# A change to a kernel

A Trainium2 kernel in Tile for eight cores. Each change is traced through the code before it is run; then its result is given, and at the end why.

## The inputs

From the reference program:

~~~python
kernel_name = 'mk_early_fusion_d1_tok_img768_r4_5a510f'
~~~

The reference program's inputs, by name, type and shape, before any split over the cores:

~~~text
x: bfloat16 [32, 3, 96, 96]
txt: bfloat16 [32, 77, 192]
L0_tok_offset_w: bfloat16 [512, 3, 16, 16]
L0_tok_offset_b: bfloat16 [512]
L0_tok_dconv_w: bfloat16 [192, 3, 16, 16]
L0_tok_bn_gamma: bfloat16 [192]
L0_tok_bn_beta: bfloat16 [192]
L0_attn_W_qkv: bfloat16 [192, 576]
L0_attn_b_qkv: bfloat16 [576]
L0_ffn_slots: bfloat16 [64, 192]
L0_ffn_scale: bfloat16 [64]
L0_ffn_fc1_weight: bfloat16 [64, 192, 768]
L0_ffn_fc1_bias: bfloat16 [64, 768]
L0_ffn_fc2_weight: bfloat16 [64, 768, 192]
L0_ffn_fc2_bias: bfloat16 [64, 192]
L0_ffn_norm_weight: bfloat16 [192]
~~~

## The kernel

This version passes the check below.

~~~python
import numpy as np
import ml_dtypes
import concourse.bass as bass
from concourse import mybir
from concourse.libnrt import PhysicalAddress
from concourse.replica_groups import get_dma_mask_from_physical, logical_to_physical_core_id
BF = mybir.dt.bfloat16
F32 = mybir.dt.float32
I32 = mybir.dt.int32
ACT = mybir.ActivationFunctionType
ALU = mybir.AluOpType
AX = mybir.AxisListType
ENG = mybir.EngineType
GROUPS = [list(range(8))]
CORES = ("core_a", "core_b", "hbm")
NB = 4
R = 2
XP = 100
TXT = 77
WP = 96
IMG = 36
T = IMG + TXT
D = 192
D1 = D + 1
EPS = 1e-5
LOGEXP = "natural_log_exp_and_others"
GELU = "gelu_and_others"
def input_shard_spec():
    return {
        "x": (CORES, None, None, None),
        "txt": (CORES, None, None),
        "L0_ffn_fc1_weight": (CORES, None, None),
        "L0_ffn_fc1_bias": (CORES, None),
        "L0_ffn_fc2_weight": (CORES, None, None),
        "L0_ffn_fc2_bias": (CORES, None),
    }
C_ID, C_SEL, C_NSEL, C_MASK, C_PERM = 0, 128, 224, 320, 320 + T
C_END = C_PERM + T + 1
def _constants():
    real = np.array([(i % 6) * 6 + 2 * (i // 6 % 3) + i // 18 for i in range(IMG)] + list(range(IMG, T)))
    t, s = real[:, None], real[None, :]
    mask = np.where(s >= t, np.float32(0.99) ** np.maximum(s - t, 0).astype(np.float32), 0.0) / np.sqrt(np.float32(D))
    c = np.zeros((128, C_END), dtype=np.float32)
    c[:, :128] = np.eye(128)
    c[:T, C_MASK:C_MASK + T] = mask
    for b in range(NB):
        for ho in range(6):
            for q in range(4):
                c[b * 24 + ho * 4 + q, C_SEL + q * 24 + ho * 4 + b] = 1.0
    c[:, C_NSEL:C_NSEL + 96] = -c[:, C_SEL:C_SEL + 96]
    c[np.arange(T), C_PERM + real] = 1.0
    return c.astype(ml_dtypes.bfloat16)
def kernel(tc, ins, outs):
    nc = tc.nc
    V, S, P, G = nc.vector, nc.scalar, nc.tensor, nc.gpsimd
    out = outs[0]
    x, txt = ins["x"], ins["txt"]
    consts_d = nc.inline_tensor(_constants(), name="consts")
    with tc.tile_pool(name="sb", bufs=1) as sb, \
            tc.tile_pool(name="wk", bufs=4) as wk, \
            tc.tile_pool(name="ps", bufs=1, space=bass.MemoryType.PSUM) as ps, \
            tc.tile_pool(name="hbm", bufs=1, space=bass.MemoryType.DRAM) as hbm, \
            tc.manual_schedule(engines={ENG.Activation, ENG.DVE, ENG.PE, ENG.SP, ENG.Pool}):
        def bank(n=512, dt=F32, parts=128, name="t"):
            return ps.tile([parts, n], dt, name=name, tag="t", bufs=3)
        def one(tag, n=512, parts=128):
            return ps.tile([parts, n], F32, name=tag, tag=tag)
        st = sb.tile([WP, 3, 768], BF, name="st")
        V.memset(st[:, :, 0:192], 0.0)
        V.memset(st[:, 2:3, 576:768], 0.0)
        G.memset(st[:, 0:2, 576:768], 0.0)
        zt = sb.tile([128, 512], BF, name="zt")
        V.memset(zt[:], 0.0)
        cst = sb.tile([128, C_END], BF, name="cst")
        ow = sb.tile([128, 4, 768], BF, name="ow")
        owd = [ins["L0_tok_offset_w"][i * 256:(i + 1) * 256].rearrange("(q o) c h w -> o q (c h w)", q=2) for i in range(2)]
        nc.sync.dma_start(out=ow[:, 0:2, :], in_=owd[0])
        nc.scalar.dma_start(out=cst[:, 0:C_NSEL], in_=consts_d[:, 0:C_NSEL])
        ident = cst[:, 0:128]
        mask = cst[:T, C_MASK:C_MASK + T]
        sel = cst[:WP, C_SEL:C_SEL + 96]
        nsel = cst[:WP, C_NSEL:C_NSEL + 96]
        perm = cst[:T, C_PERM:C_PERM + T + 1]
        for b in range(NB):
            eng = (nc.sync, nc.scalar)[b % 2]
            p0 = b * 24
            xb = x[b].rearrange("c h w -> c (h w)")
            src = bass.AP(tensor=xb.tensor, offset=xb[0:1, 2 * 96:2 * 96 + 1].offset, ap=[[384, 22], [9216, 3], [1, 768]])
            eng.dma_start(out=st[p0 + 1:p0 + 23], in_=src)
        xe = x.rearrange("b c h w -> b c (h w)")
        G.dma_start(out=st[0:WP:24, :, 192:768], in_=xe[:, :, 0:576])
        G.dma_start(out=st[23:WP:24, :, 0:576], in_=xe[:, :, 90 * 96:96 * 96])
        nc.sync.dma_start(out=ow[:, 2:4, :], in_=owd[1])
        S.preload_act_table_set(LOGEXP)
        owT = sb.tile([97, 8, 512], BF, name="owT")
        nc.sync.dma_start(out=cst[:, C_NSEL:], in_=consts_d[:, C_NSEL:])
        nc.sync.dma_start(out=owT[96:97, 0, :], in_=ins["L0_tok_offset_b"].rearrange("(a n) -> a n", a=1))
        ofz = sb.tile([128, 4, 6, WP], BF, name="ofz")
        G.memset(ofz[:], 0.0)
        txs = sb.tile([TXT, NB, D], BF, name="txs")
        nc.sync.dma_start(out=txs[:], in_=txt.rearrange("b t d -> t b d"))
        dw = sb.tile([96, 2, 768], BF, name="dw")
        nc.sync.dma_start(out=dw[:], in_=ins["L0_tok_dconv_w"].rearrange("(h o) c y x -> o h (c y x)", h=2))
        wq = sb.tile([97, 2, 577], BF, name="wq")
        G.memset(wq[96:97, 1, :], 0.0)
        nc.sync.dma_start(out=wq[:96, :, 0:576], in_=ins["L0_attn_W_qkv"].rearrange("(h p) n -> p h n", h=2))
        nc.sync.dma_start(out=wq[96:97, 0, 0:576], in_=ins["L0_attn_b_qkv"].rearrange("(a n) -> a n", a=1))
        htok = sb.tile([T, NB, D1], BF, name="htok")
        gb = sb.tile([96, 2, 2], BF, name="gb")
        nc.sync.dma_start(out=gb[:, 0, :], in_=ins["L0_tok_bn_gamma"].rearrange("(h p) -> p h", h=2))
        nc.sync.dma_start(out=gb[:, 1, :], in_=ins["L0_tok_bn_beta"].rearrange("(h p) -> p h", h=2))
        nw = sb.tile([T, D], BF, name="nw")
        nc.sync.dma_start(out=nw[:], in_=ins["L0_ffn_norm_weight"].rearrange("(a n) -> a n", a=1).to_broadcast([T, D]))
        b2 = sb.tile([8, D], BF, name="b2")
        nc.sync.dma_start(out=b2[:], in_=ins["L0_ffn_fc2_bias"][:, :])
        w1 = sb.tile([97, 8, 2, 768], BF, name="w1")
        w2 = sb.tile([128, 8, 6, D], BF, name="w2")
        nc.sync.dma_start(out=w1[96:97, :, 0, :], in_=ins["L0_ffn_fc1_bias"].rearrange("(a s) n -> a s n", a=1))
        for s in range(8):
            nc.sync.dma_start(out=w1[:96, s], in_=ins["L0_ffn_fc1_weight"][s].rearrange("(h p) o -> p h o", h=2))
        for s in range(8):
            nc.sync.dma_start(out=w2[:, s], in_=ins["L0_ffn_fc2_weight"][s].rearrange("(j p) o -> p j o", j=6))
        epsv = sb.tile([128, 10], F32, name="epsv")
        eps_at = {}
        def const(val):
            if val not in eps_at:
                eps_at[val] = len(eps_at)
                V.memset(epsv[:, eps_at[val]:eps_at[val] + 1], val)
            return eps_at[val]
        SQ = float(np.sqrt(192.0))
        for val in (0.0, -1.0, EPS, EPS * EPS / (1 + EPS), D * EPS, float(np.log(SQ)), -float(np.log(SQ)), 1e-30):
            const(val)
        def rsqrt(dst, src, eps, np_, gain=1.0):
            i, g = const(eps), const(0.0 if gain == 1.0 else float(np.log(gain)))
            S.activation(dst, src, ACT.Ln, bias=epsv[:np_, i:i + 1])
            S.activation(dst, dst, ACT.Exp, scale=-0.5, bias=epsv[:np_, g:g + 1])
        def keep_warm(n, cols=512, tag="sacc0"):
            w = one(tag) if tag else bank()
            for _ in range(n):
                P.matmul(w[:, 0:cols], zt[:, 0:128], zt[:, 0:cols], start=True, stop=True, skip_group_check=True)
        ones = sb.tile([T, 128], BF, name="ones")
        V.memset(ones[:], 1.0)
        onef = sb.tile([128, 1], F32, name="onef")
        V.memset(onef[:], 1.0)
        XD = sb.tile([WP, 8, 3, XP], BF, name="XD")
        YD = sb.tile([WP, 7, 3, XP], BF, name="YD")
        XY = sb.tile([WP, 7, 3, XP], BF, name="XY")
        for t_ in (XD, YD):
            f = t_[:].rearrange("p r c w -> p (r c) w")
            V.memset(f[:, :, 0:R], 0.0)
            V.memset(f[:, :, R + 95:XP], 0.0)
        xT = sb.tile([97, 6, 2, 4, 24], BF, name="xT")
        G.memset(xT[96:97, :, 0, 0, :], 1.0)
        slots = sb.tile([64, D], BF, name="slots")
        G.dma_start(out=slots[:], in_=ins["L0_ffn_slots"][:, :])
        sscale = sb.tile([64, 1], BF, name="sscale")
        G.dma_start(out=sscale[:], in_=ins["L0_ffn_scale"].rearrange("(s a) -> s a", a=1))
        dwr = sb.tile([96, 2, 832], BF, name="dwr")
        V.memset(dwr[:, :, 0:64], 0.0)
        xh = sb.tile([97, 2, NB, T], BF, name="xh")
        V.memset(xh[96:97, 0], 1.0)
        yr = sb.tile([97, 8, 2, 8, NB], BF, name="yr")
        V.memset(yr[96:97, :, 0], 1.0)
        wT = sb.tile([128, 16, D], BF, name="wT")
        V.memset(wT[:, 8:16], 0.0)
        qT = sb.tile([96, 2, NB, T], BF, name="qT")
        kT = sb.tile([96, 2, NB, T], BF, name="kT")
        s1 = sb.tile([TXT, 2, NB], F32, name="s1")
        g1 = sb.tile([TXT, NB], F32, name="g1")
        junk = sb.tile([T, D], BF, name="junk")
        xt1 = sb.tile([TXT, NB, D], BF, name="xt1")
        ssq = sb.tile([64, 1], F32, name="ssq")
        sj = sb.tile([64, D], BF, name="sj")
        sl = sb.tile([64, D], BF, name="sl")
        slT = sb.tile([96, 2, 64], BF, name="slT")
        nm = sb.tile([TXT, NB], F32, name="nm")
        wm = sb.tile([97, 2], F32, name="wm")
        b2T = sb.tile([128, 2, 8], BF, name="b2T")
        nws = sb.tile([T, D], BF, name="nws")
        def conv_weights():
            for h in range(2):
                G.tensor_copy(dwr[:, h, 64:].rearrange("o (y c x) -> o y c x", c=3, y=16),
                              dw[:, h].rearrange("o (c y x) -> o y c x", c=3, y=16))
            starts = [64 + q * 192 for q in range(4)] + [128 + q * 192 for q in range(4)] + [j * 192 for j in range(5)]
            pts = []
            for k0, k1 in ((0, 5), (5, 8), (8, 13)):
                pts.append(bank(1024, BF))
                for k in range(k0, k1):
                    n = min(128, 832 - starts[k])
                    for h in range(2):
                        o0 = (k - k0) * 192 + h * 96
                        P.transpose(pts[-1][:n, o0:o0 + 96], dwr[:, h, starts[k]:starts[k] + n], ident[:96, :96])
            return pts
        def conv_weights_out(pts):
            wTf = wT[:].rearrange("p k o -> p (k o)")
            S.copy(wTf[:, 0:960], pts[0][:, 0:960])
            S.copy(wTf[:, 960:1536], pts[1][:, 0:576])
            S.copy(wTf[0:64, 1536:2304], pts[2][0:64, 192:960])
            S.copy(wTf[64:128, 2304:3072], pts[2][64:128, 0:768])
        def text_sum(b):
            S.activation(junk[:TXT], txs[:, b], ACT.Copy, accum_out=s1[:, 0, b:b + 1])
        def text_centre():
            S.mul(nm[:], s1[:, 0], -1.0 / D)
            for b in range(NB):
                S.activation(txc[:, b, 0:D], txs[:, b], ACT.Identity, bias=nm[:, b:b + 1])
            for b in range(NB):
                S.activation(junk[:TXT], txc[:, b, 0:D], ACT.Square, accum_out=s1[:, 1, b:b + 1])
            S.mul(txc[:, :, D], nm[:], -1.0)
            nc.sync.dma_start(out=htok[IMG:T], in_=txc[:])
        def text_rstd():
            rsqrt(g1[:], s1[:, 1], D * EPS, TXT, SQ)
        def text_norm():
            for b in range(NB):
                S.mul(xt1[:, b], txc[:, b, 0:D], g1[:, b:b + 1])
            S.activation(sl[:], slots[:], ACT.Copy, scale=ssq[:])
            S.mul(nws[:], nw[:], float((1.0 + EPS) ** -0.5))
        def centre_v():
            wv = wq[:, :, 384:576]
            V.tensor_reduce(wm[:], wv, axis=AX.X, op=ALU.add)
            V.tensor_scalar(wm[:], wm[:], 1.0 / D, None, op0=ALU.mult)
            V.tensor_sub(wv, wv, wm[:].unsqueeze(2).to_broadcast([97, 2, D]))
            V.tensor_copy(wq[:, :, 576], wm[:])
        def text_transpose():
            pt = bank(1024, BF)
            for h in range(2):
                for b in range(NB):
                    o0 = (h * NB + b) * 78
                    P.transpose(pt[:96, o0:o0 + TXT], xt1[:, b, h * 96:(h + 1) * 96], ident[:TXT, :TXT])
            pu = bank(1024, BF)
            for h in range(2):
                P.transpose(pu[:96, h * 64:h * 64 + 64], sl[:, h * 96:(h + 1) * 96], ident[:64, :64])
            P.transpose(pu[:, 128:136], b2[:, 0:128], ident[:8, :8])
            P.transpose(pu[:, 136:144], b2[:, 64:192], ident[:8, :8])
            return pt, pu
        def text_out(pt, pu):
            S.copy(xh[:96, :, :, IMG:T], pt[:96, 0:8 * 78].rearrange("p (h b t) -> p h b t", h=2, b=NB)[:, :, :, 0:TXT])
            S.copy(slT[:].rearrange("p h s -> p (h s)"), pu[:96, 0:128])
            S.copy(b2T[:].rearrange("p i s -> p (i s)"), pu[:, 128:144])
        def text_qk(which):
            dst = (qT, kT)[which]
            pqs = []
            for h in range(2):
                pqs.append(one(("off0", "sacc2")[h], NB * TXT, 96) if which else bank(NB * TXT, parts=96))
                for c in range(2):
                    kk = 97 - c
                    o0 = which * D + h * 96
                    P.matmul(pqs[h][:], wq[:kk, c, o0:o0 + 96], xh[:kk, c, :, IMG:T], start=c == 0, stop=c == 1)
            def out_copy(copy):
                for h in range(2):
                    copy(dst[:, h, :, IMG:T], pqs[h][:].rearrange("p (b t) -> p b t", b=NB))
            return out_copy
        keep_warm(5, tag=None)
        owr = sb.tile([128, 4, 768], BF, name="owr", tag="owr")
        owp = {}
        def transpose_weights(o):
            V.tensor_copy(owr[:, o].rearrange("o (y c x) -> o y c x", c=3, y=16),
                          ow[:, o].rearrange("o (c y x) -> o y c x", c=3, y=16))
            owp[o] = bank(1024, BF) if o > 1 else ps.tile([128, 1024], BF, name="owp%d" % o, tag="off%d" % o)
            for k in range(8):
                P.transpose(owp[o][:96, k * 128:(k + 1) * 128], owr[:, o, k * 96:(k + 1) * 96], ident)
        def offset_weights(o):
            (V.tensor_copy if o % 2 else S.copy)(owT[:96, :, o * 128:(o + 1) * 128],
                                                 owp[o][:96, :].rearrange("p (k o) -> p k o", k=8))
        for o in range(2):
            transpose_weights(o)
        def spread(t4):
            return t4[:].rearrange("p w h (y c x) -> p (h y) c w x", y=2, c=3)
        def win(t, r0, c0):
            return t[:, r0:r0 + 4, :, c0:c0 + 96].rearrange("p y c (w x) -> p y c w x", w=6)
        xacc = [one("sacc%d" % i) for i in range(3)]
        def patches_out(pr):
            flat = pr[:].rearrange("p w h n -> p (w h n)")
            for i in range(12):
                n = min(128, 1152 - i * 96)
                o0 = (i % 4) * 96
                P.matmul(xacc[i // 4][:n, o0:o0 + 96], flat[:, i * 96:i * 96 + n], sel, start=True, stop=True,
                         skip_group_check=True)
        sacc = []
        def accumulate(pr, first, last, m, blocks=range(9)):
            flat = pr[:].rearrange("p w h n -> p (w h n)")
            for i in blocks:
                o0 = (i % 5) * 96
                P.matmul(sacc[i // 5][:, o0:o0 + 96], flat[:, i * 128:(i + 1) * 128], m,
                         start=first and i % 5 == 0, stop=last, skip_group_check=True)
        pr0 = sb.tile([WP, 6, 2, 96], BF, name="pr0")
        str_ = st[:].rearrange("p c (r w x) -> p r c w x", r=8, w=6)
        stv = st[:].rearrange("p c (r w) -> p c r w", r=8)
        offset_weights(0)
        G.tensor_sub(YD[:, :, :, R:R + 96].rearrange("p r c w -> p c r w"), stv[:, :, 1:8], stv[:, :, 0:7])
        for k in range(4):
            V.tensor_copy(spread(pr0)[:, k], str_[:, R + k])
        offset_weights(1)
        patches_out(pr0)
        keep_warm(2, tag=None)
        for i in (1, 0, 2):
            (V.tensor_copy if i == 1 else S.copy)(
                xT[:96, 2 * i:2 * i + 2].rearrange("p a b c d -> p (a b c d)"), xacc[i][:96, 0:384])
        offp = []
        d = sb.tile([WP, 2, 384], BF, name="d")
        def offsets_out(qo, first=True, last=True):
            for wo in range(6):
                i = (qo * 6 + wo) * WP
                n = min(128, 24 * WP - i)
                P.matmul(offp[wo // 4][:n, (wo % 4) * 128:(wo % 4 + 1) * 128],
                         ofz[:].rearrange("p a w n -> p (a w n)")[:, i:i + n], ident,
                         start=first and qo == 0 and wo % 4 == 0, stop=last and qo == 3, skip_group_check=True)
        def offsets_in(qo):
            pt = bank(144)
            k = 0
            for q in range(4):
                for kh in range(2):
                    kk = 97 if k == 0 else 96
                    P.matmul(pt[:], owT[:kk, k, qo * 128:(qo + 1) * 128], xT[:kk, :, kh, q, :],
                             start=k == 0, stop=k == 7)
                    k += 1
            return (ofz[:, qo].rearrange("p w (b h q) -> p w h b q", b=4, h=6)[:, :, :, :, qo],
                    pt[:].rearrange("p (w h b) -> p w h b", w=6, h=6))
        taken = offsets_in(0)
        S.copy(*taken)
        transpose_weights(2)
        transpose_weights(3)
        V.tensor_sub(XD[:, :, :, R:R + 95].rearrange("p r c w -> p c r w"), stv[:, :, :, 1:96], stv[:, :, :, 0:95])
        V.tensor_copy(XD[:, :, :, R - 1:R].rearrange("p r c w -> p c r w"), stv[:, :, :, 0:1])
        V.tensor_scalar(XD[:, :, :, R + 95:R + 96].rearrange("p r c w -> p c r w"), stv[:, :, :, 95:96], -1.0, None, op0=ALU.mult)
        offset_weights(2)
        offset_weights(3)
        V.tensor_sub(XY[:, :, :, 0:XP - 1], XD[:, 1:8, :, 0:XP - 1], XD[:, 0:7, :, 0:XP - 1])
        centre_v()
        offp += [one("off0"), one("off1")]
        for qo in range(4):
            if qo < 3:
                taken = offsets_in(qo + 1)
            offsets_out(qo)
            if qo < 3:
                S.copy(*taken)
        sacc += [one("sacc0"), one("sacc1")]
        accumulate(pr0, True, False, sel)
        cw = conv_weights()
        keep_warm(2, tag="sacc2")
        text_sum(0)
        dv = d[:].rearrange("p y (k w j) -> p y k w j", k=4, w=6)
        for yx in range(2):
            S.copy(dv[:, yx, :, 0:4], offp[0][:WP, 0:512].rearrange("p (w k j y) -> p y k w j", w=4, k=4, j=16)[:, yx])
            V.tensor_copy(dv[:, yx, :, 4:6], offp[1][:WP, 0:256].rearrange("p (w k j y) -> p y k w j", w=2, k=4, j=16)[:, yx])
        rp = sb.tile([WP, 4, 2, 384], BF, name="rp")
        V.tensor_scalar(rp[:, 0], d[:], 0.0, 1.0, op0=ALU.max, op1=ALU.min)
        V.tensor_scalar(rp[:, 1], d[:], 0.0, -1.0, op0=ALU.min, op1=ALU.max)
        m1 = const(-1.0)
        S.activation(rp[:, 2], d[:], ACT.Relu, bias=epsv[:WP, m1:m1 + 1])
        S.activation(rp[:, 3], d[:], ACT.Relu, scale=-1.0, bias=epsv[:WP, m1:m1 + 1])
        far = sb.tile([WP, 2], F32, name="far")
        both = sb.tile([WP, 2, 384], BF, name="both")
        bjunk = sb.tile([WP, 2, 384], BF, name="bjunk")
        bprod = sb.tile([WP, 384], BF, name="bprod")
        def far_flags():
            S.activation(both[:], d[:], ACT.Abs)
            S.activation(both[:], both[:], ACT.Relu, bias=epsv[:WP, m1:m1 + 1])
            S.activation(bjunk[:], both[:], ACT.Relu, bias=epsv[:WP, m1:m1 + 1], accum_out=far[:, 1:2])
        def far_both():
            V.tensor_mul(bprod[:], both[:, 0], both[:, 1])
            S.activation(bjunk[:, 0], bprod[:], ACT.Copy, accum_out=far[:, 0:1])
        fs = sb.tile([1, 2], F32, name="fs")
        fi = sb.tile([1, 1], I32, name="fi")
        def far_sum():
            farp.append(bank(2, parts=1))
            P.matmul(farp[0][:], onef[:WP], far[:], start=True, stop=True)
        def far_level():
            V.tensor_scalar(fs[:], farp[0][:], 0.0, None, op0=ALU.is_gt)
            V.scalar_tensor_tensor(fi[:], fs[:, 1:2], 2.0, fs[:, 0:1], op0=ALU.mult, op1=ALU.add)
        farp, levels = [], []
        def load_level():
            levels.append(nc.values_load(fi[0:1, 0:1], min_val=0, max_val=3))
        txc = sb.tile([TXT, NB, D1], BF, name="txc", tag="owr")
        def text_rest():
            for b in (1, 2, 3):
                text_sum(b)
            S.activation(sj[:], slots[:], ACT.Square, accum_out=ssq[:])
            text_centre()
        def slots_floor():
            V.tensor_scalar(ssq[:], ssq[:], 1e-10, None, op0=ALU.max)
            rsqrt(ssq[:], ssq[:], 0.0, 64)
        def slots_scale():
            V.tensor_mul(ssq[:], ssq[:], sscale[:])
        gaps = {0: far_flags, 1: text_rest, 3: far_both, 5: lambda: (slots_floor(), conv_weights_out(cw), text_rstd()),
                9: far_sum, 10: slots_scale, 11: far_level, 12: load_level, 13: text_norm}
        shift = [0, -1, 1, -2]
        wgt = sb.tile([WP, 4, 4, 384], BF, name="wgt")
        def cross(i, j):
            return win(XY, R + shift[i], R + shift[j]), wgt[:, i, j, :], (i == 3) != (j == 3)
        def weights(i, j0, j1):
            V.tensor_mul(wgt[:, i, j0:j1], rp[:, j0:j1, 1, :], rp[:, i, 0, :].unsqueeze(1).to_broadcast([WP, j1 - j0, 384]))
        def spread_weights(w):
            return w.rearrange("p (k w x) -> p k w x", k=4, w=6).unsqueeze(2).to_broadcast([WP, 4, 3, 6, 16])
        def product(eng, term, name, half=None):
            img, w, neg = term
            pr = wk.tile([WP, 6, 2, 96], BF, name=name, bufs=2 if eng is G else 4)
            wb = spread_weights(w)
            if half is None:
                eng.tensor_mul(spread(pr), img, wb)
            else:
                eng.tensor_mul(spread(pr)[:, 0:3], img[:, 0:3], wb[:, 0:3])
                half.tensor_mul(spread(pr)[:, 3:4], img[:, 3:4], wb[:, 3:4])
            return pr, nsel if neg else sel
        xs_ = [(win(XD, R, R + shift[j]), rp[:, j, 1, :], j == 3) for j in range(4)]
        ys_ = [(win(YD, R + shift[j], R), rp[:, j, 0, :], j == 3) for j in range(4)]
        on_pool = [(None, ys_[1]), (None, ys_[2]), (None, ys_[3]), (1, cross(1, 2)), (1, cross(1, 3)), (2, cross(2, 1))]
        have = {None}
        on_vec = [xs_[0], xs_[1], ys_[0], (0, 0, 4), cross(0, 0), cross(0, 1), (1, 0, 4), xs_[2], xs_[3], cross(0, 2), cross(0, 3),
                  (2, 0, 2), cross(1, 0), cross(1, 1), (3, 0, 2), cross(2, 0), cross(3, 0), cross(3, 1)]
        tv, tp, n = 0.0, 0.0, 0
        pooled = []
        def feed_pool(count):
            nonlocal tp
            for _ in range(count):
                tp += 2.45
                pooled.append((tp, product(G, on_pool.pop(0)[1], "prp")))
        def drain_pool(now):
            while pooled and pooled[0][0] <= now:
                pr, m = pooled.pop(0)[1]
                accumulate(pr, False, False, m)
        feed_pool(2)
        for item in on_vec:
            if len(item) == 3 and isinstance(item[0], int):
                weights(*item)
                have.add(item[0])
                tv += 0.9
                continue
            tv += 0.68
            pr, m = product(V, item, "pr")
            drain_pool(tv)
            accumulate(pr, False, False, m)
            if on_pool and len(pooled) < 2 and on_pool[0][0] in have:
                feed_pool(1)
            keep_warm(1, 192, tag="sacc2")
            if n in gaps:
                gaps[n]()
            n += 1
        assert not on_pool
        drain_pool(1e9)
        def far_samples():
            fb = sb.tile([WP, 6144], F32, name="fb", tag="og")
            d32, cur, hat = (fb[:, i * 768:(i + 1) * 768].rearrange("p (y n) -> p y n", y=2) for i in range(3))
            acc, tmp = (fb[:, 2304 + i * 1152:3456 + i * 1152].rearrange("p (w h n) -> p w h n", w=6, h=2) for i in range(2))
            for half in range(2):
                for qo in range(4):
                    oz, op_ = offsets_in(qo)
                    if half:
                        V.tensor_sub(oz, op_, oz)
                    else:
                        V.tensor_copy(oz, op_)
                for qo in range(4):
                    offsets_out(qo, half == 0, half == 1)
            d3 = d32.rearrange("p y (k w j) -> p y k w j", k=4, w=6)
            for yx in range(2):
                V.tensor_copy(d3[:, yx, :, 0:4], offp[0][:WP, 0:512].rearrange("p (w k j y) -> p y k w j", w=4, k=4, j=16)[:, yx])
                V.tensor_copy(d3[:, yx, :, 4:6], offp[1][:WP, 0:256].rearrange("p (w k j y) -> p y k w j", w=2, k=4, j=16)[:, yx])
            V.tensor_scalar(d32, d32, 97.0, -97.0, op0=ALU.min, op1=ALU.max)
            top = sb.tile([WP, 1], F32, name="top")
            topb = sb.tile([WP, 1], BF, name="topb")
            V.tensor_reduce(top[:], d32.rearrange("p y n -> p (y n)"), axis=AX.X, op=ALU.max, apply_absolute_value=True)
            V.tensor_copy(topb[:], top[:])
            pt = bank(WP, parts=1)
            P.matmul(pt[:], topb[:], ident[:WP, :WP], start=True, stop=True)
            mf = sb.tile([1, 1], F32, name="mf")
            mi = sb.tile([1, 1], I32, name="mi")
            mb_ = sb.tile([1, 1], BF, name="mb_")
            ms = sb.tile([WP, 1], F32, name="ms")
            V.tensor_reduce(mf[:], pt[:], axis=AX.X, op=ALU.max)
            V.tensor_scalar(mf[:], mf[:], 2.5, 97.0, op0=ALU.add, op1=ALU.min)
            V.tensor_copy(mi[:], mf[:])
            V.tensor_copy(mb_[:], mi[:])
            pt = bank(1, parts=WP)
            P.matmul(pt[:], ones[0:1, :WP], mb_[:], start=True, stop=True)
            V.tensor_copy(ms[:], pt[:])
            reach = nc.values_load(mi[0:1, 0:1], min_val=0, max_val=97)
            FP, PW = 97, 290
            FN = 112640
            xpad = hbm.tile([12, FN], BF, name="xpad")
            xi = xpad[:, FP * PW:FP * PW + 96 * PW].rearrange("c (h w) -> c h w", w=PW)[:, :, FP:FP + 96]
            wide = xpad[:].rearrange("c n -> (c n)").rearrange("(p n) -> p n", p=128)
            for n0 in range(0, 10560, 512):
                n1_ = min(10560, n0 + 512)
                nc.sync.dma_start(out=wide[:, n0:n1_], in_=zt[:, 0:n1_ - n0])
            nc.sync.dma_start(out=xi, in_=x.rearrange("b c h w -> (b c) h w"))
            wn = wgt[:].rearrange("p i j n -> p (i j n)")
            V.memset(wn, 0.0)
            V.memset(acc, 0.0)
            V.tensor_scalar(cur[:, 0], d32[:, 0], ms[:], None, op0=ALU.add)
            span = reach * 2 + 1
            with tc.For_i(0, span, 1) as i:
                V.scalar_tensor_tensor(hat[:, 0], cur[:, 0], -1.0, cur[:, 0], op0=ALU.mult, op1=ALU.max)
                V.tensor_scalar(hat[:, 0], hat[:, 0], -1.0, 1.0, op0=ALU.mult, op1=ALU.add)
                V.tensor_scalar(cur[:, 0], cur[:, 0], -1.0, None, op0=ALU.add)
                V.tensor_scalar(cur[:, 1], d32[:, 1], ms[:], None, op0=ALU.add)
                with tc.For_i(0, span, 1) as j:
                    at = (i + FP - reach) * PW + (j + FP - reach)
                    for b in range(NB):
                        nc.sync.dma_start(
                            out=wn[b * 24:b * 24 + 24, 0:3480].rearrange("p (c f) -> p c f", c=3),
                            in_=xpad[b * 3:b * 3 + 3, bass.ds(at, 96 * PW)].rearrange("c (p f) -> p c f", p=24))
                    V.scalar_tensor_tensor(hat[:, 1], cur[:, 1], -1.0, cur[:, 1], op0=ALU.mult, op1=ALU.max)
                    V.tensor_scalar(hat[:, 1], hat[:, 1], -1.0, 1.0, op0=ALU.mult, op1=ALU.add)
                    V.tensor_scalar(cur[:, 1], cur[:, 1], -1.0, None, op0=ALU.add)
                    V.tensor_scalar(hat[:, 1], hat[:, 1], 0.0, None, op0=ALU.max)
                    V.scalar_tensor_tensor(hat[:, 1], hat[:, 0], 0.0, hat[:, 1], op0=ALU.max, op1=ALU.mult)
                    V.tensor_mul(tmp.rearrange("p w h (y c x) -> p (h y) c w x", y=2, c=3),
                                 wn[:, 0:3480].rearrange("p (c r w) -> p r c w", c=3, r=4)[:, :, :, 0:96].rearrange(
                                     "p r c (w x) -> p r c w x", w=6),
                                 hat[:, 1].rearrange("p (k w x) -> p k w x", k=4, w=6).unsqueeze(2).to_broadcast([WP, 4, 3, 6, 16]))
                    V.tensor_add(acc, acc, tmp)
            pr = wk.tile([WP, 6, 2, 96], BF, name="pr")
            V.tensor_copy(pr[:], acc)
            accumulate(pr, True, True, sel)
        level = levels[0]
        with tc.If(level > 0, preferred_fallthrough_block=True) as corners:
            for i in (2, 3):
                weights(i, 2, 4)
            late, m = product(G, cross(2, 2), "prp", V)
            for i, j in ((2, 3), (3, 2)):
                pr, mj = product(V, cross(i, j), "pr")
                accumulate(pr, False, False, mj)
            pr = wk.tile([WP, 6, 2, 96], BF, name="pr")
            img, w, neg = cross(3, 3)
            assert not neg
            wb = spread_weights(w)
            accumulate(late, False, False, m)
            for w0, w1_ in ((0, 4), (4, 6)):
                V.tensor_mul(spread(pr)[:, :, :, w0:w1_], img[:, :, :, w0:w1_], wb[:, :, :, w0:w1_])
                accumulate(pr, False, True, sel, range(w0 * 3 // 2, w1_ * 3 // 2))
        with corners.Else():
            keep_warm(6, tag="sacc2")
        with tc.If(level > 1, preferred_fallthrough_block=False):
            far_samples()
        sT = sb.tile([128, 9, 96], BF, name="sT")
        S.copy(sT[:, 0:5].rearrange("p i n -> p (i n)"), sacc[0][:, 0:480])
        V.tensor_copy(sT[:, 5:9].rearrange("p i n -> p (i n)"), sacc[1][:, 0:384])
        text_out(*text_transpose())
        yp = [one("off1", 144), one("sacc1", 144)]
        wTf = wT[:].rearrange("p k o -> p (k o)")
        for h in range(2):
            for par in range(2):
                for q in range(4):
                    for k, blk in ((4 * par + q, 2 * par), (8 + 4 * par + q, 1)):
                        o0 = k * D + h * 96
                        n = 96 if h else 128
                        P.matmul(yp[h][:n, par * 72:par * 72 + 72], wTf[:, o0:o0 + n], sT[:, blk:9:3, q * 24:(q + 1) * 24],
                                 start=q == 0 and blk != 1, stop=q == 3 and blk == 1)
        yp = [y[:96] for y in yp]
        bst = sb.tile([96, 12], F32, name="bst")
        bsr = sb.tile([96, 8, 12], F32, name="bsr")
        for h in range(2):
            V.bn_stats(bst[:, h * 6:(h + 1) * 6], yp[h])
        text_out_q = text_qk(0)
        text_out_k = text_qk(1)
        text_out_q(S.copy)
        S.preload_act_table_set(GELU)
        text_out_k(S.copy)
        keep_warm(8, tag="sacc0")
        halves = sb.tile([96, 2], F32, name="halves")
        V.memset(halves[:], -0.5)
        with tc.collective(replica_groups=GROUPS, shared_outs=[bsr[:]], sems=1) as cc:
            inc = cc.remote_dma_broadcast_einops(bsr[:], bst[:], remote_sem=cc.sems[0], repeat="R p f -> S p R f")
            cc.wait_inc(cc.sems[0], inc, acquire=[bsr[:]])
        T1 = T + 1
        U = T1 // 2
        og = sb.tile([U, 8, NB, 2 * D], BF, name="og", tag="og")
        mv = sb.tile([96, 2, 2], F32, name="mv")
        for h in range(2):
            V.bn_aggr(mv[:, h], bsr[:, :, h * 6:(h + 1) * 6])
        bsc = sb.tile([96, 2], F32, name="bsc")
        bbi = sb.tile([96, 2], F32, name="bbi")
        mg = sb.tile([96, 2], F32, name="mg")
        V.tensor_scalar(bsc[:], mv[:, :, 1], EPS, None, op0=ALU.add)
        G.tensor_tensor(bsc[:], bsc[:], halves[:], op=ALU.pow)
        G.memset(og[:, 0:2], 0.0)
        V.scalar_tensor_tensor(mg[:], mv[:, :, 0], -1.0, gb[:, 0, :], op0=ALU.mult, op1=ALU.mult)
        V.tensor_mul(bbi[:], mg[:], bsc[:])
        V.tensor_add(bbi[:], bbi[:], gb[:, 1, :])
        V.tensor_mul(bsc[:], bsc[:], gb[:, 0, :])
        hT = sb.tile([96, 2, NB, IMG], BF, name="hT")
        for h in range(2):
            S.activation(hT[:, h].rearrange("p b i -> p i b"), yp[h].rearrange("p (i b) -> p i b", b=NB),
                         ACT.Gelu, bias=bbi[:, h:h + 1], scale=bsc[:, h:h + 1])
        S.preload_act_table_set(LOGEXP)
        NI = NB * IMG
        sm = bank(NI, parts=96)
        for h in range(2):
            P.matmul(sm[:], ones[:96, :96], hT[:, h], start=h == 0, stop=h == 1)
        keep_warm(3, tag="sacc1")
        xc = sb.tile([97, 2, NI], BF, name="xc")
        sq = sb.tile([96, 2, NI], BF, name="sq")
        for h in range(2):
            V.scalar_tensor_tensor(xc[:96, h], sm[:], -1.0 / D, hT[:, h].rearrange("p b t -> p (b t)"), op0=ALU.mult, op1=ALU.add)
        V.tensor_mul(sq[:], xc[:96], xc[:96])
        pqk = [one(t_, 2 * NI, 96) for t_ in ("off0", "sacc2")]
        def image_qk(which, c):
            kk = 97 - c
            for h in range(2):
                o0 = which * D + h * 96
                P.matmul(pqk[which][:, h * NI:(h + 1) * NI], wq[:kk, c, o0:o0 + 96], xc[:kk, c],
                         start=h == 0 and c == 1, stop=c == 0, skip_group_check=True)
        vr = bank(NI)
        for h in range(2):
            P.matmul(vr[:], ones[:96, :128], sq[:, h], start=h == 0, stop=h == 1)
        for which in range(2):
            image_qk(which, 1)
        pm = bank(NB, parts=IMG)
        for b in range(NB):
            for h in range(2):
                P.matmul(pm[:, b:b + 1], hT[:, h, b, :], ones[:96, 0:1], start=h == 0, stop=h == 1)
        pt = bank(1024, BF)
        for b in range(NB):
            for h in range(2):
                P.transpose(pt[:IMG, b * D + h * 96:b * D + h * 96 + 96], xc[:96, h, b * IMG:(b + 1) * IMG], ident[:96, :96])
        rs = sb.tile([128, NI], F32, name="rs")
        ie, ig, im = const(D * EPS), const(float(np.log(SQ))), const(-float(np.log(SQ)))
        S.activation(rs[:], vr[:], ACT.Ln, bias=epsv[:, ie:ie + 1])
        S.activation(xc[96:97, 0], rs[96:97], ACT.Exp, scale=0.5, bias=epsv[96:97, im:im + 1])
        S.activation(rs[:96], rs[:96], ACT.Exp, scale=-0.5, bias=epsv[:96, ig:ig + 1])
        for which in range(2):
            image_qk(which, 0)
        rsb = rs[:96].rearrange("p (b t) -> p b t", b=NB)
        for which, dst in ((0, qT), (1, kT)):
            V.tensor_mul(dst[:, :, :, 0:IMG], pqk[which][:].rearrange("p (h b t) -> p h b t", h=2, b=NB),
                         rsb.unsqueeze(1).to_broadcast([96, 2, NB, IMG]))
        for bb in (slice(0, 2), slice(2, 4)):
            G.tensor_mul(xh[:96, :, bb, 0:IMG], xc[:96].rearrange("p h (b t) -> p h b t", b=NB)[:, :, bb],
                         rsb[:, bb].unsqueeze(1).to_broadcast([96, 2, 2, IMG]))
        G.memset(og[:, 2:8], 0.0)
        S.copy(htok[0:IMG, :, 0:D], pt[:IMG, 0:NB * D].rearrange("p (b d) -> p b d", b=NB))
        S.mul(htok[0:IMG, :, D], pm[:], 1.0 / D)
        pairs = ((0, 1), (2, 3))
        v = sb.tile([T, NB, D1], BF, name="v")
        pp = sb.tile([T, NB, T], BF, name="pp")
        keep_warm(2, tag="sacc1")
        scps, pvs = [], []
        def values(pr2):
            pvs.append(one("sacc%d" % pr2, 2 * D1, T))
            for i, b in enumerate(pairs[pr2]):
                for c in range(2):
                    kk = 97 - c
                    P.matmul(pvs[pr2][:, i * D1:(i + 1) * D1], xh[:kk, c, b, :], wq[:kk, c, 384:577], start=c == 0, stop=c == 1)
            S.copy(v[:, 2 * pr2:2 * pr2 + 2].rearrange("p b d -> p (b d)"), pvs[pr2][:])
        values(0)
        for pr2, bs in enumerate(pairs):
            scps.append(bank(2 * T, parts=T))
            for i, b in enumerate(bs):
                for c in range(2):
                    P.matmul(scps[pr2][:, i * T:(i + 1) * T], kT[:, c, b, :], qT[:, c, b, :], start=c == 0, stop=c == 1)
            V.tensor_mul(pp[:, bs[0]:bs[0] + 2], scps[pr2][:].rearrange("p (b s) -> p b s", b=2),
                         mask.unsqueeze(1).to_broadcast([T, 2, T]))
        values(1)
        h2p = [one("off0", parts=T), one("off1", parts=T)]
        for pr2, bs in enumerate(pairs):
            for i, b in enumerate(bs):
                o = h2p[pr2][:, i * D1:(i + 1) * D1]
                P.matmul(o, ident[:T, :T], htok[:, b, :], start=True, stop=False)
                P.matmul(o, pp[:, b, :], v[:, b, :], start=False, stop=True)
        keep_warm(8, tag="sacc1")
        h2 = sb.tile([T, NB, D], BF, name="h2")
        hm = sb.tile([T, NB], F32, name="hm")
        vs = sb.tile([T, 2 * NB], F32, name="vs")
        un = sb.tile([T, NB, D], BF, name="un")
        xn = sb.tile([T, NB, D], BF, name="xn")
        ju = sb.tile([T, 3, D], BF, name="ju")
        nrm = sb.tile([T, NB], F32, name="nrm")
        dgt = sb.tile([T, NB, T], BF, name="dgt")
        tokT = sb.tile([96, 2, NB, T], BF, name="tokT")
        def hc(pr2):
            return h2p[pr2][:, 0:2 * D1].rearrange("p (b d) -> p b d", b=2)
        def var_sum(b):
            S.activation(junk[:], hc(b // 2)[:, b % 2, 0:D], ACT.Square, accum_out=vs[:, b:b + 1])
        for pr2, bs in enumerate(pairs):
            V.tensor_mul(un[:, bs[0]:bs[0] + 2], hc(pr2)[:, :, 0:D], nws[:].unsqueeze(1).to_broadcast([T, 2, D]))
        for b in (2, 3, 1):
            V.scalar_tensor_tensor(ju[:, b - 1], un[:, b], 1.0, un[:, b], op0=ALU.mult, op1=ALU.mult,
                                   accum_out=vs[:, NB + b:NB + b + 1])
        var_sum(0)
        S.activation(junk[:], un[:, 0], ACT.Square, accum_out=vs[:, NB:NB + 1])
        for b in (1, 2, 3):
            var_sum(b)
        i0, i1 = const(EPS * EPS / (1 + EPS)), const(1e-30)
        S.activation(vs[:, NB:], vs[:, NB:], ACT.Ln, bias=epsv[:T, i1:i1 + 1])
        S.activation(vs[:, 0:NB], vs[:, 0:NB], ACT.Ln, scale=1.0 / D, bias=epsv[:T, i0:i0 + 1])
        S.activation(vs[:], vs[:], ACT.Exp, scale=-0.5)
        V.scalar_tensor_tensor(nrm[:], vs[:, 0:NB], 1e5, vs[:, NB:], op0=ALU.mult, op1=ALU.min)
        tkp = []
        for b in range(NB):
            if b % 2:
                S.activation(dgt[:, b], ident[:T, :T], ACT.Copy, scale=nrm[:, b:b + 1])
            else:
                V.tensor_scalar(dgt[:, b], ident[:T, :T], nrm[:, b:b + 1], None, op0=ALU.mult)
        for pr2, bs in enumerate(pairs):
            tkp.append(bank(4 * T, parts=96))
            for i, b in enumerate(bs):
                for h in range(2):
                    o0 = (h * 2 + i) * T
                    P.matmul(tkp[pr2][:, o0:o0 + T], un[:, b, h * 96:(h + 1) * 96], dgt[:, b], start=True, stop=True)
            (V.tensor_copy if pr2 else S.copy)(tokT[:, :, bs[0]:bs[0] + 2, :],
                                               tkp[pr2][:].rearrange("p (h b t) -> p h b t", h=2, b=2))
        keep_warm(1, tag="sacc1")
        lst = [bank(2 * T, parts=64) for _ in range(2)]
        lts = [one("sacc0", 256, T), one("sacc2", 256, T)]
        dm = sb.tile([64, NB], F32, name="dm")
        dg = sb.tile([64, NB, 64], BF, name="dg")
        for pr2, bs in enumerate(pairs):
            bb = slice(bs[0], bs[0] + 2)
            for c in range(2):
                P.matmul(lst[pr2][:], slT[:, c, :], tokT[:, c, bb, :], start=c == 0, stop=c == 1)
            V.tensor_reduce(dm[:, bb], lst[pr2][:].rearrange("p (b t) -> p b t", b=2), axis=AX.X, op=ALU.max, negate=True)
        for b in range(NB):
            for c in range(2):
                P.matmul(lts[0][:, b * 64:(b + 1) * 64], tokT[:, c, b, :], slT[:, c, :], start=b == 0 and c == 0, stop=False,
                         skip_group_check=True)
        keep_warm(1, tag="sacc1")
        for bs in pairs:
            bb = slice(bs[0], bs[0] + 2)
            V.tensor_mul(dg[:, bb], ident[:64, :64].unsqueeze(1).to_broadcast([64, 2, 64]),
                         dm[:, bb].unsqueeze(2).to_broadcast([64, 2, 64]))
            for b in bs:
                P.matmul(lts[0][:, b * 64:(b + 1) * 64], ones[:64, :T], dg[:, b, :], start=False, stop=b == NB - 1,
                         skip_group_check=True)
        for b in range(NB):
            V.tensor_scalar(xn[:, b], un[:, b], vs[:, b:b + 1], None, op0=ALU.mult)
        for b in range(NB):
            for c in range(2):
                P.matmul(lts[1][:, b * 64:(b + 1) * 64], tokT[:, c, b, :], slT[:, c, :], start=c == 0, stop=c == 1)
        de = sb.tile([T, NB, 64], BF, name="de")
        S.activation(de[:].rearrange("p b s -> p (b s)"), lts[0][:], ACT.Exp)
        dsp = bank(256, parts=96)
        P.matmul(dsp[:], ones[:T, :96], de[:].rearrange("p b s -> p (b s)"), start=True, stop=True)
        yps = bank(512, parts=96)
        for h in range(2):
            for b in range(NB):
                o0 = (h * NB + b) * 64
                P.matmul(yps[:, o0:o0 + 64], xn[:, b, h * 96:(h + 1) * 96], de[:, b, :], start=True, stop=True)
        dsr = sb.tile([96, 256], F32, name="dsr")
        S.activation(dsr[:], dsp[:], ACT.Ln)
        S.activation(dsr[:], dsr[:], ACT.Exp, scale=-1.0)
        keep_warm(5, tag="sacc0")
        cm = sb.tile([T, NB], F32, name="cm")
        V.tensor_reduce(cm[:], lts[1][:].rearrange("p (b s) -> p b s", b=NB), axis=AX.X, op=ALU.max, negate=True)
        ys = sb.tile([96, 8, 2, 8, NB], BF, name="ys")
        for h in range(2):
            V.tensor_mul(ys[:, :, h].rearrange("p S s b -> p b S s"),
                         yps[:, h * 256:(h + 1) * 256].rearrange("p (b S s) -> p b S s", b=NB, S=8),
                         dsr[:].rearrange("p (b S s) -> p b S s", b=NB, S=8))
        with tc.collective(replica_groups=GROUPS, shared_outs=[yr[:]], sems=1) as cc:
            inc = cc.remote_dma_broadcast_einops(
                yr[:96].rearrange("p R h s b -> p R (h s b)"), ys[:].rearrange("p S h s b -> p S (h s b)"),
                remote_sem=cc.sems[0], rearrange="R p S f -> S p R f")
            cc.wait_inc(cc.sems[0], inc, acquire=[yr[:]])
        ce = sb.tile([T, NB, 64], BF, name="ce")
        cs = sb.tile([T, NB], F32, name="cs")
        cn = sb.tile([T, NB, 64], BF, name="cn")
        for b in range(NB):
            S.activation(ce[:, b], lts[1][:, b * 64:(b + 1) * 64], ACT.Exp, bias=cm[:, b:b + 1], accum_out=cs[:, b:b + 1])
        S.preload_act_table_set(GELU)
        V.reciprocal(cs[:], cs[:])
        V.tensor_mul(cn[:], ce[:], cs[:].unsqueeze(2).to_broadcast([T, NB, 64]))
        cT = sb.tile([64, NB, T1], BF, name="cT")
        pt = bank(512, parts=64)
        for b in range(NB):
            P.matmul(pt[:, b * T1:(b + 1) * T1], cn[:, b], perm, start=True, stop=True)
        V.tensor_copy(cT[:].rearrange("p b t -> p (b t)"), pt[:, 0:NB * T1])
        for i in range(2):
            V.tensor_copy(hm[:, 2 * i:2 * i + 2], hc(i)[:, :, D])
            V.tensor_tensor(h2[:, 2 * i:2 * i + 2], hc(i)[:, :, 0:D], hm[:, 2 * i:2 * i + 2].unsqueeze(2).to_broadcast([T, 2, D]),
                            op=ALU.add)
        hg = sb.tile([128, 8, 6, 32], BF, name="hg", tag="owr")
        for sp in range(4):
            f1 = bank()
            for si in range(2):
                s = 2 * sp + si
                for j in range(6):
                    o0 = si * 192 + j * 32
                    for c in range(2):
                        kk = 97 - c
                        P.matmul(f1[:, o0:o0 + 32], w1[:kk, s, c, j * 128:(j + 1) * 128],
                                 yr[:kk, :, c, s, :], start=c == 0, stop=c == 1)
            S.activation(hg[:, 2 * sp:2 * sp + 2].rearrange("p s j b -> p (s j b)"), f1[:, 0:384], ACT.Gelu)
        cuts = ((0, 0, 128), (64, 64, 64))
        y2s = [sb.tile([128, 8, 8, NB], BF, name="y2s%d" % i) for i in range(2)]
        y2r = [sb.tile([128, 8, 8, NB], BF, name="y2r%d" % i) for i in range(2)]
        y2c = sb.tile([64, NB, D], BF, name="y2c")
        def combine(b, d0, d1):
            for k in range(2):
                P.matmul(fos[b][:, k * D + d0:k * D + d1], cT[:, b, k:T1:2], y2c[:, b, d0:d1], start=False, stop=k == 1 and d1 == D,
                         skip_group_check=True)
        with tc.collective(replica_groups=GROUPS, shared_outs=[y2r[0][:], y2r[1][64:128]], sems=2) as cc:
            for i, (d0, p0, n) in enumerate(cuts):
                y2p = bank(256)
                for s in range(8):
                    for j in range(6):
                        P.matmul(y2p[:, s * 32:(s + 1) * 32], w2[:, s, j, d0:d0 + 128], hg[:, s, j, :],
                                 start=j == 0, stop=j == 5)
                V.tensor_add(y2s[i][p0:].rearrange("p S s b -> p s S b"),
                             y2p[p0:].rearrange("p (s S b) -> p s S b", s=8, S=8),
                             b2T[p0:, i].unsqueeze(2).unsqueeze(3).to_broadcast([n, 8, 8, NB]))
                inc = cc.remote_dma_broadcast_einops(
                    y2r[i][p0:].rearrange("p R s b -> p R (s b)"), y2s[i][p0:].rearrange("p S s b -> p S (s b)"),
                    remote_sem=cc.sems[i], rearrange="R p S f -> S p R f")
            fos = [one(t_, parts=U) for t_ in ("sacc0", "sacc1", "sacc2", "off0")]
            for b in range(NB):
                for k in range(2):
                    P.matmul(fos[b][:, k * D:(k + 1) * D], perm[:, k:T1:2], h2[:, b, :], start=k == 0, stop=False,
                             skip_group_check=True)
            for i in range(2):
                cc.wait_inc(cc.sems[i], inc, acquire=[y2r[i][cuts[i][1]:]])
        for i, (d0, p0, n) in enumerate(cuts):
            pt = bank(512, BF, parts=64)
            for b in range(NB):
                P.transpose(pt[:, b * n:(b + 1) * n], y2r[i][p0:, :, :, b].rearrange("p R s -> p (R s)"), ident[p0:, p0:])
            V.tensor_copy(y2c[:, :, i * 128:i * 128 + n], pt[:, 0:NB * n].rearrange("p (b d) -> p b d", b=NB))
            if i == 0:
                for b in range(NB):
                    combine(b, 0, 128)
        ot = sb.tile([U, NB, 2, D], BF, name="ot")
        def to_root(arm, r):
            base = arm.logical - arm.logical % 8
            root = logical_to_physical_core_id(base, arm.node_id_4)
            return root, get_dma_mask_from_physical(logical_to_physical_core_id(base + r, arm.node_id_4), root)
        with tc.collective(replica_groups=GROUPS, shared_outs=[og[:]], sems=NB) as cc:
            for b in range(NB):
                combine(b, 128, D)
                (V.tensor_copy if b % 2 else S.copy)(ot[:, b].rearrange("p k d -> p (k d)"), fos[b][:, 0:2 * D])
            for arm in tc.SwitchCoreId([ENG.Pool]):
                rank = arm.logical % 8
                if rank:
                    root, mask_ = to_root(arm, rank)
                    pa = PhysicalAddress.from_phys(root, node_id=arm.node_id_4)
                    for i in range(NB):
                        cc.remote_dma(og[:, rank, i], ot[:, i].rearrange("p k d -> p (k d)"), remote_sem=cc.sems[i], pid=pa.pnc, routing_id=pa.rid, dma_engine_mask=mask_)
                else:
                    cc.wait_entry_barrier(synchronizes=[og[:]])
                    total = sum(to_root(arm, r)[1].bit_count() for r in range(1, 8))
                    for i in range(NB):
                        cc.wait_inc(cc.sems[i], total, acquire=[og[:, 1:8, i]])
        ow_ = out[:, :, :].tensor
        for b in range(NB):
            eng = (nc.sync, nc.scalar)[b % 2]
            eng.dma_start(out=bass.AP(tensor=ow_, offset=b * T * D, ap=[[2 * D, U - 1], [1, 2 * D]]),
                          in_=ot[0:U - 1, b].rearrange("p k d -> p (k d)"))
        nc.sync.dma_start(out=out[0:NB, T - 1:T, :].rearrange("b t d -> t b d"), in_=ot[U - 1:U, :, 0, :])
        for b in range(NB):
            src = bass.AP(tensor=ow_, offset=(NB + b) * T * D, ap=[[2 * D, U - 1], [NB * T * D, 7], [1, 2 * D]])
            (nc.sync, nc.scalar)[b % 2].dma_start(out=src, in_=og[0:U - 1, 1:8, b, :])
        nc.sync.dma_start(out=out[NB:, T - 1:T, :].rearrange("b t d -> t b d"),
                          in_=og[U - 1:U, 1:8, :, 0:D].rearrange("p r b d -> p (r b) d"))
~~~

## The check

Each version is built for the chip and then run in the instruction-level simulator with its race detector on. The run must end, and the outputs must be finite and agree with the reference within bounds. A version can fail by a data race, a semaphore race, a deadlock, NaN or inf, wrong values, a read of memory that it has not written, or a refusal by the build. The simulator fills memory that was never written with NaN and refuses most reads of bytes that still belong to an earlier tile. Tile gives a tile its slot at its first write; tiles of one tag take their slots in the order in which the code first writes them, while other ready work may be reordered; a deadlock over slots is found when the kernel is built.

## Change 1, to the kernel above

~~~diff
--- before.py
+++ after.py
@@ -184,7 +184,7 @@
             starts = [64 + q * 192 for q in range(4)] + [128 + q * 192 for q in range(4)] + [j * 192 for j in range(5)]
             pts = []
             for k0, k1 in ((0, 5), (5, 8), (8, 13)):
-                pts.append(bank(1024, BF))
+                pts.append(ps.tile([128, 1024], BF, name="cw%d" % k0, tag="off%d" % (k0 // 5 - 1)) if k0 else bank(1024, BF))
                 for k in range(k0, k1):
                     n = min(128, 832 - starts[k])
                     for h in range(2):
@@ -335,13 +335,13 @@
                 S.copy(*taken)
         sacc += [one("sacc0"), one("sacc1")]
         accumulate(pr0, True, False, sel)
-        cw = conv_weights()
         keep_warm(2, tag="sacc2")
         text_sum(0)
         dv = d[:].rearrange("p y (k w j) -> p y k w j", k=4, w=6)
         for yx in range(2):
             S.copy(dv[:, yx, :, 0:4], offp[0][:WP, 0:512].rearrange("p (w k j y) -> p y k w j", w=4, k=4, j=16)[:, yx])
             V.tensor_copy(dv[:, yx, :, 4:6], offp[1][:WP, 0:256].rearrange("p (w k j y) -> p y k w j", w=2, k=4, j=16)[:, yx])
+        cw = conv_weights()
         rp = sb.tile([WP, 4, 2, 384], BF, name="rp")
         V.tensor_scalar(rp[:, 0], d[:], 0.0, 1.0, op0=ALU.max, op1=ALU.min)
         V.tensor_scalar(rp[:, 1], d[:], 0.0, -1.0, op0=ALU.min, op1=ALU.max)
@@ -381,8 +381,9 @@
             rsqrt(ssq[:], ssq[:], 0.0, 64)
         def slots_scale():
             V.tensor_mul(ssq[:], ssq[:], sscale[:])
-        gaps = {0: far_flags, 1: text_rest, 3: far_both, 5: lambda: (slots_floor(), conv_weights_out(cw), text_rstd()),
-                9: far_sum, 10: slots_scale, 11: far_level, 12: load_level, 13: text_norm}
+        gaps = {0: far_flags, 1: text_rest, 3: far_both, 5: lambda: (slots_floor(), text_rstd()),
+                8: lambda: (far_sum(), slots_scale(), text_norm()), 10: far_level, 11: load_level,
+                12: lambda: (text_out(*text_transpose()), conv_weights_out(cw))}
         shift = [0, -1, 1, -2]
         wgt = sb.tile([WP, 4, 4, 384], BF, name="wgt")
         def cross(i, j):
@@ -439,6 +440,7 @@
         drain_pool(1e9)
         def far_samples():
             fb = sb.tile([WP, 6144], F32, name="fb", tag="og")
+            offp[:] = [one("off0"), one("off1")]
             d32, cur, hat = (fb[:, i * 768:(i + 1) * 768].rearrange("p (y n) -> p y n", y=2) for i in range(3))
             acc, tmp = (fb[:, 2304 + i * 1152:3456 + i * 1152].rearrange("p (w h n) -> p w h n", w=6, h=2) for i in range(2))
             for half in range(2):
@@ -534,7 +536,7 @@
         sT = sb.tile([128, 9, 96], BF, name="sT")
         S.copy(sT[:, 0:5].rearrange("p i n -> p (i n)"), sacc[0][:, 0:480])
         V.tensor_copy(sT[:, 5:9].rearrange("p i n -> p (i n)"), sacc[1][:, 0:384])
-        text_out(*text_transpose())
+        keep_warm(1, tag="sacc2")
         yp = [one("off1", 144), one("sacc1", 144)]
         wTf = wT[:].rearrange("p k o -> p (k o)")
         for h in range(2):
~~~

### Trace

1. The diff in order.
 - `conv_weights`: `pts[0]` stays a `t` bank. The tiles for `k0` 5 and 8 become `ps.tile` with tag `"off%d" % (k0 // 5 - 1)`.
 - The call `cw = conv_weights()` moves below the `dv` copies that read `offp`.
 - `gaps`: `conv_weights_out(cw)` goes from gap 5 to gap 12, behind `text_out(*text_transpose())`. `far_sum`, `slots_scale` and `text_norm` go to 8, `far_level` to 10, `load_level` to 11.
 - `far_samples`: `offp[:]` is renewed with tags `off0`, `off1`.
 - Before `yp`: the text transpose gives way to `keep_warm(1, tag="sacc2")`.

2. Do the gap numbers still exist? `on_vec` has 18 entries, 4 of them `weights`, so there are 14 products and `n` runs 0 to 13. Gap 12 runs. In gap 8 `slots_scale` precedes `text_norm`, so `ssq` is scaled before `S.activation(sl[:], ..., scale=ssq[:])`; `g1` comes from gap 5. `far_sum` (8), `far_level` (10), `load_level` (11) keep their order. Closed.

3. Are there enough `t` banks at gap 12? Bufs are 3. `cw[0]` holds one from `conv_weights` until gap 12. `farp[0]` takes one at gap 8 and is last read by `far_level` at gap 10. `pt` and `pu` are then the second and third. The `t` count itself fits.

4. Are `off0` and `off1` free when `conv_weights` begins? `offp[0]` and `offp[1]` are last read by `S.copy(dv[...], offp[0]...)` and `V.tensor_copy(dv[...], offp[1]...)`, traced before the new call. The renewed `offp` in `far_samples` means its `offsets_out` writes fresh tiles rather than the old ones. Closed for the first user of each tag.

5. Which tag does each `conv_weights` tile get? The loop runs over `(0, 5), (5, 8), (8, 13)`.
 - `k0 = 0`: falsy, so `bank(1024, BF)`.
 - `k0 = 5`: `5 // 5 - 1 = 0`, tag `off0`, name `cw5`.
 - `k0 = 8`: `8 // 5 = 1`, minus 1 is 0, tag `off0`, name `cw8`.
 
 Both land on `off0`. The pool `ps` has `bufs=1` and this `ps.tile` gives no `bufs`, so the tag has one slot. `off1` is not used by `conv_weights` at all.

6. Can `cw8` take the slot in time? Its first write is the TensorE transpose for `k = 8`, issued in the third trip. It needs `cw5` released, and a release depends on all accessors of `cw5`. The last accessor is `S.copy(wTf[:, 960:1536], pts[1][:, 0:576])` in `conv_weights_out`, now in gap 12.

7. Could ScalarE reach that copy while TensorE stands at the `k = 8` transpose? All five engines are under `tc.manual_schedule`, so the traced order per engine is taken. In gap 12 Python evaluates `text_out(*text_transpose())` first. Its `S.copy(xh[...], pt[...])` precedes the `pts[1]` copy on ScalarE, and reads `pt`, written by TensorE transposes issued after the blocked `cw8` ones. So TensorE waits for ScalarE's `cw5` copy, and ScalarE waits for TensorE's text transposes: a cycle.

8. Does another chain confirm or loosen it? `product(V, ..., "pr")` uses 4 bufs, each freed by `accumulate` on TensorE, also behind the blocked transposes; VectorE runs dry after four products. `far_sum` is behind them too. Within `conv_weights_out` alone, the copies of `pts[0]`, then `pts[1]`, then `pts[2]` would drain in order, but ScalarE reaches them only behind the copies of `text_out`, which wait for TensorE as in step 7. Nothing loosens the cycle.

9. Remaining places, briefly. `wT` is still filled before the `yp` matmuls; its `V.memset(wT[:, 8:16], 0.0)` comes early. `text_out` writes `xh`, `slT`, `b2T` well before `text_qk`. `keep_warm(1, tag="sacc2")` writes only a scratch bank, a legal TensorE target. The transposes write bf16 into bf16 PSUM tiles with even runs of 96 columns from even offsets, so by the Trainium skill's page on PSUM each element lands at its own address.

10. Weighing: the gap order, `t` count and `offp` renewal hold. The tag arithmetic gives two simultaneously live tiles one slot, on every schedule and before any value can be read. The forecast is a deadlock over slot `off0`, most likely reported while the kernel is built.

Verdict before the run: it deadlocks (chance of passing: 3 in 100).

### Result

The version deadlocked.

~~~text
concourse.bass_interp.DeadlockException: Deadlock detected!
Tile cw8_405 (needed by I-406, InstMatmult from kernel.py::192) is waiting for a slot of tag 'off0' of pool 'ps' (bufs=1); all of that tag's slots are held by cw5_398.
Tile pr_517 (needed by I-518, InstTensorTensor from kernel.py::400) is waiting for a slot of tag 'pr' (without tag= or offset=, a tile's tag is its name) of pool 'wk' (bufs=4); all of that tag's slots are held by pr_433, pr_449, pr_477, pr_491.
Tile prp_511 (needed by I-512, InstTensorTensor from kernel.py::400) is waiting for a slot of tag 'prp' (without tag= or offset=, a tile's tag is its name) of pool 'wk' (bufs=2); all of that tag's slots are held by prp_429, prp_431.
If the tiles on a line above must be live at the same time, raise bufs= for their tag or give some of them another tag.
Core 0, ins I-407, InstMatmult from kernel.py::192 deadlocked waiting for instruction I-406, InstMatmult from kernel.py::192 to start in instruction I-407
Core 0, ins I-408, InstMatmult from kernel.py::192 deadlocked waiting for instruction I-406, InstMatmult from kernel.py::192 to start in instruction I-408
Core 0, ins I-410, InstMatmult from kernel.py::192 deadlocked waiting for instruction I-408, InstMatmult from kernels/tile_own_a
~~~

## Trying a fix

Step 5 found this: the message's `cw8_405` waits for the one slot of `off0`, held by `cw5_398`, because `k0 // 5 - 1` gives 0 twice. The `pr` and `prp` lines follow, as step 8 says for `pr`. A repair can send `cw8` to `off1`.

~~~diff
--- before.py
+++ after.py
@@ -185,5 +185,5 @@
             pts = []
             for k0, k1 in ((0, 5), (5, 8), (8, 13)):
-                pts.append(ps.tile([128, 1024], BF, name="cw%d" % k0, tag="off%d" % (k0 // 5 - 1)) if k0 else bank(1024, BF))
+                pts.append(ps.tile([128, 1024], BF, name="cw%d" % k0, tag="off%d" % (k0 // 8)) if k0 else bank(1024, BF))
                 for k in range(k0, k1):
                     n = min(128, 832 - starts[k])
~~~

`k0 // 8` gives 0 for 5 and 1 for 8, so the two tiles hold separate slots. Both offset tiles are read out before `conv_weights`, and gap 12 empties `cw5` and `cw8` before the renewed `offp`, `text_qk(1)` and `yp` need them. The PSUM total stays at eight banks: three `t`, three `sacc`, two `off`. The remaining risk is a fault in the moved gaps that the deadlock hid; the order of their reads and writes shows none. Chance of passing: 88 in 100.

The patched version passed the check.

The pass confirms that the patched version builds and ends with outputs within bounds, so `cw5` and `cw8` can be live together; it was not run on a chip. The patch cures the fault for the check and gives up nothing of the change. The moved gaps and the renewed `offp` passed only together, and no printed result shows whether the branch `level > 1` was taken. The check asked for no other mending.

## Why change 1 failed

A tile's slot passes on only after the last access to the tile that holds it, so on a one-slot tag that access may not wait, directly or through other engines, for the next tile's first write. The slot count comes from `bufs=1` on `ps`. Before the change, `bank` gave all three tiles the tag `t` with `bufs=3`, so all three transposed tiles could be live until `conv_weights_out` read them.

On a chip. The build stops while the instructions are being ordered, so no program exists and nothing reaches a chip.

The trace in hindsight. Step 5 decided it by evaluating the tag for both values of `k0`; steps 6 and 7 closed the cycle through the moved copy. Step 8 is confirmed in kind, and the message adds the two `prp` tiles, which the step did not mention. Step 9 is false in one detail: of the transposes that the change moves, only those of `conv_weights` write runs of 96 columns. The moved text transposes write runs of `TXT` = 77 columns, 78 apart, and then runs of 64 and 8. A run of 77 is odd, so its last element is paired with a zero, which falls in the spare 78th column that `text_out` does not read; the step's conclusion stands. The pass of the patched version bears out steps 2 and 3 and the conclusion of step 9 as far as the check goes, since the gap order, the `t` count and the moved text transpose stand unchanged in it. For the renewed `offp` of step 4 it shows that the code builds, but not that the branch which writes those tiles was taken.

To carry over. When a change computes a pool tag from a loop value, evaluate the expression for every trip, and where two tiles share a one-slot tag check that the last access to the first tile does not wait, directly or through other engines, for the second tile's first write.
